# A change to a kernel

A Trainium2 kernel in raw Bass. Each change is traced through the code before it is run; then its result is given, and at the end why.

## The inputs

From the reference program:

~~~python
kernel_name = 'mk_xattn_ffn_d1_seqx_r8_15c625'
~~~

The reference program's inputs, by name, type and shape:

~~~text
x: float32 [64, 128, 128]
ctx_1024: float32 [64, 120, 128]
mask_BxS2_bf0: bool [64, 120]
L0_xattn_wq: float32 [128, 128]
L0_xattn_bq: float32 [128]
L0_xattn_wk: float32 [128, 128]
L0_xattn_bk: float32 [128]
L0_xattn_wv: float32 [128, 128]
L0_xattn_bv: float32 [128]
L0_xattn_wo: float32 [128, 128]
L0_xattn_bo: float32 [128]
L0_ffn_gate_w: float32 [128, 8]
L0_ffn_bias: float32 [8]
L0_ffn_up_w: float32 [8, 128, 512]
L0_ffn_up_b: float32 [8, 512]
L0_ffn_down_w: float32 [8, 512, 128]
L0_ffn_down_b: float32 [8, 128]
L0_ffn_sw_up: float32 [128, 512]
L0_ffn_sb_up: float32 [512]
L0_ffn_sw_down: float32 [512, 128]
L0_ffn_sb_down: float32 [128]
~~~

## The kernel

This version passes the check below. Parts that the changes do not touch are left out, as marked.

~~~python
from contextlib import ExitStack
import numpy as np
import concourse.bass as bass
from concourse import mybir
F32 = mybir.dt.float32
F32R = mybir.dt.float32r
BF16 = mybir.dt.bfloat16
U8 = mybir.dt.uint8
I32 = mybir.dt.int32
ALU = mybir.AluOpType
ACT = mybir.ActivationFunctionType
AX = mybir.AxisListType
NB, LQ, LK, D = 64, 128, 120, 128
NE, FF = 8, 512
GB = 4
NG = NB // GB
T = GB * LQ
TK = GB * LK
BIG = float(2.0 ** 100)
EPS = 1e-5
SCALE = float(1.0 / np.sqrt(8.0))
TOK = NB * LQ
NT = 2 * TOK // T + NE - 1
REGION = TOK + T
XROWS = NE * REGION + (NE - 1) * T
RW = 140
R_W, R_F, R_ID, R_PAD = 128, 136, 137, 138
WW = 2064
W_UPL, W_DNH, W_DNL, W_UPB, W_DNB, W_F, W_OH = 512, 1024, 1536, 2048, 2052, 2053, 2056
TAIL_SLOT = 4.2
PORTIONS = ((0, 2), (2, 4), (4, 6), (6, 8), (8, 10), (10, 12), (12, 14), (14, 15), (15, 16))
NPOR = len(PORTIONS)
PORTION_OF = [p for p, (a, z) in enumerate(PORTIONS) for _ in range(a, z)]
PB = 4 * max(z - a for a, z in PORTIONS)
NRB = 4
EARLY = 6
TILES = ([("shared", n) for n in range(EARLY)] + [("routed", r) for r in range(NT)]
         + [("shared", n) for n in range(EARLY, NG)])
R0 = EARLY
LATE0 = EARLY + NT
FIN0 = LATE0 + 3
NX, NP, RG, NWT, NXT, NWS, NYO, NF = 5, 8, 5, 4, 3, 4, 3, 5
C_ID, C_TRIL, C_PRIO, C_MJ, C_SEL, C_EPS = 0, 128, 256, 264, 268, 272
C_BASE, C_TAU, C_EO, C_REG, C_TOK, C_PAD, C_N = 274, 282, 322, 331, 340, 404, 408
KB = LK // 4
HW = 9
HEAD_AT = (0, 23, 46, 96)
RANK, SCAN = 18, 5
# ... lines 49 to 64 left out
def mask_constants():
    c = np.zeros((4, 32, 4, 128), np.float32)
    key = KB * np.arange(4)[None, :, None] + np.arange(KB)[:, None, None]
    c[:, 0:KB] = np.where(key > np.arange(128), -BIG, 0.0)
    c[:, KB] = 1.0
    one = np.zeros((4, 32, 32), np.float32)
    one[:, 0:KB, 0:KB] = np.eye(KB)
    return c.reshape(128, 512), one.reshape(128, 32)
def stage_order():
    plan = []
    def at(slot, stage, n, i=0):
        time = 7.0 * slot if slot <= 64 else 448 + TAIL_SLOT * (slot - 64)
        plan.append((time, len(plan), stage, n, i))
# ... lines 78 to 124 left out
    for after, stage in ((.1, "x1st"), (.1, "ln2"), (2.0, "rs2"), (3.0, "nb2"), (3.2, "xh2"), (5.0, "x2T"), (6.0, "x2Ts"), (7.0, "router")):
# ... lines 126 to 147 left out
        for (stage, i), after in zip((("er", 0), ("route", 0), ("route", 1), ("route", 2), ("rank", 0), ("place", 0)), steps):
# ... lines 149 to 151 left out
    t0, step = end - 0.5, 1.6
    for ti, (kind, n) in enumerate(TILES):
        def on(k, stage, i=0, ti=ti):
            plan.append((t0 + step * (4 * ti + k), len(plan), stage, ti, i))
# ... lines 156 to 168 left out
        on(8.7, "yT")
        if kind == "routed":
            on(8.8, "yo")
            on(8.9, "send")
        elif ti < FIN0:
            on(8.8, "yo")
    waiting = [n for kind, n in TILES[:FIN0] if kind == "shared"]
    late, f, done = list(range(FIN0, len(TILES))), 0, []
    while waiting or late:
        time = t0 + step * 4 * LATE0 + 27.0 + 4.0 * f
        if late and (not waiting or t0 + step * (4 * late[0] + 8.8) <= time):
            key = ("finT", late.pop(0))
        elif waiting:
            key = ("finE", waiting.pop(0))
        if key[0] == "finT":
            time = max(time, t0 + step * (4 * key[1] + 8.8))
        done.append(time)
        load = done[f - NF + 1] + .45 if f >= NF - 1 else t0 + step * (4 * LATE0 + 9) + .01 * f
        plan.append((load, len(plan), "f_load", f, 0))
        plan.append((time - 1.5, len(plan), "fsum", f, 0))
        plan.append((time, len(plan), *key, 0))
        plan.append((time + .5, len(plan), "out", f, 0))
        f += 1
    return [(s, n, i) for _, _, s, n, i in sorted(plan)]
EMPTIES = {"xT": ("xTs", 1), "k": ("k", 1), "q": ("q", 1), "V": ("V", 1), "A": ("max", 4), "nmT": ("nmTs", 1),
           "B": ("exp", 4), "PV": ("us", 1), "tz": ("norm", 1), "tO": ("oTs", 1), "wo": ("x1", 1), "x2T": ("x2Ts", 1), "router": ("router", 1),
           "rank": ("place", 1), "up": ("gelu", 1), "down": ("ye", 1), "t_xT": ("t_xs", 1), "yT": ("yo", 1), "bo": ("bo", 1), "vis": ("vis", 1)}
def bank_table(order):
    scores, others, table = [(i, None) for i in range(5)], [(i, None) for i in range(5, 8)], {}
    freed_by = {v: k for k, (v, _) in EMPTIES.items()}
    freed_by["finT"] = "yT"
    tiles = False
    def pool(stage):
        return scores if tiles or stage in ("A", "B") else others
    for stage, n, i in [("vis", 0, 0), ("bo", 0, 0)] + order:
        if stage == "up" and not tiles:
            tiles = True
            scores += others
        if stage in EMPTIES and not (stage == "down" and i):
            table[stage, n, i] = [pool(stage).pop(0) for _ in range(EMPTIES[stage][1])]
        if stage in freed_by:
            by_half = stage in ("max", "exp")
            had = (freed_by[stage], n, i // 2 if by_half else i)
            for g, (b, _) in enumerate(table.get(had, [])):
                if not by_half or g // 2 == i % 2:
                    pool(had[0]).append((b, had + (g,)))
    return table
def xattn_moe_kernel(nc, x, ctxT, mask, maskT, wqT, wkT, wvT, woT, bqT, bkT, bvT, bo, gate_w, gbias,
                     up_w, down_w, wtail, sw_up, sb_upT, sw_down, sb_downT, consts, causal, unit, out):
    m_dram = nc.dram_tensor("m_scratch", (NB, LK), BF16, kind="Internal").ap()
    x1_dram = nc.dram_tensor("x1_scratch", (TOK, D), F32, kind="Internal").ap()
    xs_dram = nc.dram_tensor("xs_scratch", (XROWS, RW), F32, kind="Internal").ap()
    y_dram = nc.dram_tensor("y_scratch", (2 * TOK + NT * T, D), F32, kind="Internal").ap()
    w_dram = nc.dram_tensor("w_scratch", (NE * 128, WW), F32, kind="Internal").ap()
    order = stage_order()
    bank_of = bank_table(order)
    fins = [(s, n) for s, n, _ in order if s in ("finT", "finE")]
    fin_of = {key: f for f, key in enumerate(fins)}
    def fin_group(f):
        stage, ti = fins[f]
        return TILES[ti][1] if stage == "finT" else ti
    with ExitStack() as ctx:
        def sb(name, shape, dt=F32):
            return ctx.enter_context(nc.sbuf_tensor(name, shape, dt))
        def sem(name):
            return ctx.enter_context(nc.semaphore(name))
        def f(ap):
            return ap.bitcast(F32)
        banks = [ctx.enter_context(nc.psum_tensor(f"bank{i}", [128, 512], F32)) for i in range(8)]
        con = sb("con", [128, C_N])
        ident = con[:, C_ID:C_ID + 128]
# ... lines 240 to 250 left out
        vis = sb("vis", [128, NB], BF16)
# ... lines 252 to 287 left out
        x2t = sb("x2t", [128, NG, T])
# ... lines 289 to 318 left out
        shb = sb("shb", [128, 8])
# ... lines 320 to 322 left out
        ws_ = [sb(f"ws{i}", [128, 4]) for i in range(NWS)]
        ti_ = [sb(f"ti{i}", [128, 4], I32) for i in range(NWS)]
        second = sb("second", [128, 4])
        place = sb("place", [128, 4])
        am = sb("am", [128, 4])
        ar = sb("ar", [128, 4])
        tiny = sb("tiny", [128, 4])
        gf_ = [sb(f"gf{i}", [128, T]) for i in range(2)]
        ye_ = [sb(f"ye{i}", [128, T]) for i in range(2)]
        xh_ = [sb(f"xh{i}", [128, T], F32R) for i in range(2)]
        xl_ = [sb(f"xl{i}", [128, T], F32R) for i in range(2)]
        gh_ = [sb(f"gh{i}", [128, T], F32R) for i in range(RG)]
        gl_ = [sb(f"gl{i}", [128, T], F32R) for i in range(3)]
        with ExitStack() as attention:
            def asb(name, shape, dt=F32):
                return attention.enter_context(nc.sbuf_tensor(name, shape, dt))
# ... lines 339 to 345 left out
        def room(name, floats, used):
            if floats > used:
                sb(name, [128, floats - used])
        xt_ = [sb(f"xt{i}", [128, 4, RW]) for i in range(NXT)]
        wt_ = [sb("wt0", [128, WW], F32R)]
        fx_ = [sb(f"fx{i}", [128, GB, 128]) for i in range(2)]
        room("room_k", 2 * 16 * (LK + LQ), NXT * 4 * RW + WW + 2 * T)
        yo_ = [sb(f"yo{i}", [128, 4, 128]) for i in range(NYO)]
        fa_ = [sb(f"fa{i}", [128, GB, 128]) for i in range(NF)]
        room("room_v", 2 * 16 * 128, (NYO + NF) * T)
        fx_ += [sb(f"fx{i}", [128, GB, 128]) for i in range(2, NF)]
        fb_ = [sb(f"fb{i}", [128, GB, 128]) for i in range(NF)]
# ... lines 358 to 368 left out
        d_x1 = [sem(f"d_x1_{i}") for i in range(NX)]
# ... lines 370 to 372 left out
        d_y = [sem(f"d_y{i}") for i in range(NYO)]
        d_sc = [sem(f"d_sc{i}") for i in range(NRB)]
        d_t = [sem(f"d_t{i}") for i in range(NXT)]
        d_wt = [sem(f"d_wt{i}") for i in range(NWT)]
        d_f = [sem(f"d_f{i}") for i in range(NF)]
        d_out = [sem(f"d_out{i}") for i in range(NF)]
        p_set, p_tiny, p_vz, p_kb, p_qb, p_rs1, p_rs2, p_xb, p_cut, p_wl, p_lo, p_fs = map(
            sem, ("p_set", "p_tiny", "p_vz", "p_kb", "p_qb", "p_rs1", "p_rs2", "p_xb", "p_cut", "p_wl", "p_lo", "p_fs"))
# ... lines 381 to 386 left out
        v_xl, v_id2, v_wm, v_ws, v_lo, v_ye, v_yo, v_fa, v_fin = map(
            sem, ("v_xl", "v_id2", "v_wm", "v_ws", "v_lo", "v_ye", "v_yo", "v_fa", "v_fin"))
        a_xh1, a_xT, a_K, a_Q, a_V, a_ex, a_U, a_oc, a_oT, a_xh2, a_x2T, a_er, a_wh, a_xh, a_ge, a_hi = map(
            sem, ("a_xh1", "a_xT", "a_K", "a_Q", "a_V", "a_ex", "a_U", "a_oc", "a_oT", "a_xh2", "a_x2T", "a_er", "a_wh", "a_xh", "a_ge", "a_hi"))
        m_vis, m_bo, m_xT, m_K, m_Q, m_V, m_A, m_nT, m_B, m_PV, m_tz, m_tO, m_wo, m_x2T, m_rt, m_rk = map(
            sem, ("m_vis", "m_bo", "m_xT", "m_K", "m_Q", "m_V", "m_A", "m_nT", "m_B", "m_PV", "m_tz", "m_tO", "m_wo", "m_x2T", "m_rt", "m_rk"))
        m_tx, m_up, m_dn, m_yT = map(sem, ("m_tx", "m_up", "m_dn", "m_yT"))
        def scattered(p):
            return 16 * sum(2 * GB * (z - a) for q, (a, z) in enumerate(PORTIONS) if q < p and q % NRB == p % NRB)
        block = ctx.enter_context(nc.Block())
        @block.sync
        def _(e):
            def load_x(n):
                e.dma_start(x_[n % NX][:, :, :], x[GB * n:GB * n + GB].rearrange("b q d -> q b d")).then_inc(d_x[n % NX], 16)
            def load_m(n):
                for g in range(4):
                    e.dma_start(mrow_[n % 2][32 * g + KB:32 * g + KB + 1, :, :, :],
                                m_dram[GB * n:GB * n + GB].rearrange("b (c k) -> b c k", c=4).unsqueeze(0)).then_inc(d_m[n % 2], 16)
            def load_ctx(n):
                e.dma_start(cx_[n % 2][:, :], ctxT[:, TK * n:TK * n + TK]).then_inc(d_cx[n % 2], 16)
# ... lines 407 to 432 left out
            for stage, n, i in order:
# ... lines 434 to 480 left out
                elif stage == "t_load":
# ... lines 482 to 492 left out
                    row = e.value_load(tab[0:1, r:r + 1], min_val=0, max_val=XROWS - T)
                    e.dma_start(xt_[r % NXT][:, :, :], xs_dram[bass.ds(row, T)].rearrange("(p c) w -> p c w", c=4)).then_inc(d_t[r % NXT], 16)
                elif stage == "t_loadw":
                    r = TILES[n][1]
                    if r == 0:
                        e.wait_ge(d_wst, 16 * NE)
                        e.wait_ge(d_wtl, 16)
                        e.wait_ge(a_xh2, GB * NG)
                        for q in range(NX):
                            e.wait_ge(d_x1[q], 16 * ((NG - 1 - q) // NX + 1))
                    if r >= NWT:
                        e.wait_ge(v_ye, n - NWT + 1)
                    row = e.value_load(tab[0:1, NT + r:NT + r + 1], min_val=0, max_val=128 * (NE - 1))
                    e.dma_start(f(wt_[r % NWT][:, :]), w_dram[bass.ds(row, 128)]).then_inc(d_wt[r % NWT], 16)
                elif stage == "f_load":
                    ff, g = n, fin_group(n)
                    if ff == 0:
                        for q in range(NYO):
                            e.wait_ge(d_y[q], 64 * ((NT - 1 - q) // NYO + 1))
                        for r in range(NX):
                            e.wait_ge(d_x1[r], 16 * ((NG - 1 - r) // NX + 1))
                    if ff >= NF:
                        e.wait_ge(d_out[ff % NF], 16 * (ff // NF))
                        e.wait_ge(v_fin, 5 * (ff - NF + 1))
                    for c, dst in enumerate((fa_, fb_)):
                        e.dma_start(dst[ff % NF][:, :, :], y_dram[TOK * c + T * g:TOK * c + T * g + T]
                                    .rearrange("(b q) d -> q b d", b=GB)).then_inc(d_f[ff % NF], 16)
                    e.dma_start(fx_[ff % NF][:, :, :], x1_dram[T * g:T * g + T].rearrange("(b q) d -> q b d", b=GB)).then_inc(d_f[ff % NF], 16)
                elif stage == "out":
                    ff, g = n, fin_group(n)
                    e.wait_ge(v_fin, 5 * (ff + 1))
                    e.dma_start(out[GB * g:GB * g + GB].rearrange("b q d -> q b d"), fx_[ff % NF][:, :, :]).then_inc(d_out[ff % NF], 16)
            for r in range(NF):
                e.wait_ge(d_out[r], 16 * ((NG - 1 - r) // NF + 1))
        @block.scalar
        def _(e):
            e.wait_ge(d_con, 16)
            e.wait_ge(d_small, 160)
            for stage, n, i in order:
# ... lines 532 to 616 left out
                elif stage == "t_xs":
# ... lines 618 to 620 left out
                    if kind == "routed":
                        e.wait_ge(m_tx, r + 1)
                        src = banks[bank_of["t_xT", n, 0][0][0]][:, :]
                    else:
# ... lines 625 to 627 left out
                elif stage == "gelu":
                    e.wait_ge(m_up, k + 1)
                    if k == 0:
                        e.wait_ge(d_sh, 32)
                    if k >= 2:
                        if k - 2 >= 4 * FIN0:
                            e.wait_ge(p_lo, k - 2 - 4 * FIN0 + 1)
                        else:
                            e.wait_ge(v_lo, k - 1)
                    kind, r = TILES[n]
                    bias = f(wt_[r % NWT][:, W_UPB + i:W_UPB + i + 1]) if kind == "routed" else shb[:, i:i + 1]
                    e.activation(gf_[k % 2][:, :], banks[bank_of["up", n, i][0][0]][:, :], ACT.Gelu, bias=bias).then_inc(a_ge, 1)
                elif stage == "hi":
                    e.wait_ge(a_ge, k + 1)
                    if k >= RG:
                        e.wait_ge(m_dn, k - RG + 1)
                    e.activation(gh_[k % RG][:, :], gf_[k % 2][:, :], ACT.Copy).then_inc(a_hi, 1)
        @block.vector
        def _(e):
            def layer_norm_stats(n, src, stats, agg, var, s_st, s_ag, s_ve, s_rs, s_nb):
                e.wait_ge(s_nb, n)
                for b in range(GB):
                    e.bn_stats(stats[:, b, :], src[:, b, :]).then_inc(s_st, 1)
                e.wait_ge(s_st, 4 * (n + 1))
                for b in range(GB):
                    e.bn_aggr(agg[:, b, :], stats[:, b, :]).then_inc(s_ag, 1)
                e.wait_ge(s_ag, 4 * (n + 1))
                e.wait_ge(s_rs, n)
                e.tensor_scalar(var[:, :], agg[:, :, 1], EPS, None, ALU.add).then_inc(s_ve, 1)
# ... lines 657 to 687 left out
            for stage, n, i in order:
# ... lines 689 to 749 left out
                elif stage == "route":
                    a, z = GB * PORTIONS[n][0], GB * PORTIONS[n][1]
                    N = z - a
                    r0 = RANK * n
                    def bc(v):
                        return v[:, 0:N].unsqueeze(2).to_broadcast([128, N, NE])
                    prio = con[:, C_PRIO:C_PRIO + 8].unsqueeze(1).to_broadcast([128, N, NE])
                    S1, S2, EQ, M = s1[:, 0:N, :], s2[:, 0:N, :], eq[:, 0:N, :], Mb[:, 0:N, :]
                    def first_of(at, src, m, pm, hot):
                        e.wait_ge(v_top, r0 + at)
                        e.tensor_reduce(m[:, 0:N], src, AX.X, ALU.max).then_inc(v_top, 1)
                        e.wait_ge(v_top, r0 + at + 1)
                        e.tensor_tensor(EQ, src, bc(m), ALU.is_equal).then_inc(v_top, 1)
                        e.wait_ge(v_top, r0 + at + 2)
                        e.tensor_tensor(EQ, EQ, prio, ALU.mult).then_inc(v_top, 1)
                        e.wait_ge(v_top, r0 + at + 3)
                        e.tensor_reduce(pm[:, 0:N], EQ, AX.X, ALU.max).then_inc(v_top, 1)
                        e.wait_ge(v_top, r0 + at + 4)
                        e.tensor_tensor(oh[:, hot, 0:N, :], EQ, bc(pm), ALU.is_equal).then_inc(v_top, 1)
# ... lines 769 to 799 left out
                elif stage == "place":
                    a, z = GB * PORTIONS[n][0], GB * PORTIONS[n][1]
                    N = z - a
# ... lines 803 to 869 left out
                elif stage == "t_w":
                    r = TILES[n][1]
                    e.wait_ge(d_t[r % NXT], 16 * (r // NXT + 1))
                    e.wait_ge(d_wt[r % NWT], 16 * (r // NWT + 1))
                    e.wait_ge(v_ws, r)
                    e.tensor_tensor(wtmp[:, :, :], xt_[r % NXT][:, :, R_W:R_W + 8],
                                    f(wt_[r % NWT][:, W_OH:W_OH + 8]).unsqueeze(1).to_broadcast([128, 4, NE]), ALU.mult).then_inc(v_wm, 1)
                    e.tensor_scalar(second[:, :], xt_[r % NXT][:, :, R_F], f(wt_[r % NWT][:, W_F:W_F + 1]), float(TOK),
                                    ALU.not_equal, ALU.mult).then_inc(v_wm, 1)
                    e.scalar_tensor_tensor(out=place[:, :], in0=xt_[r % NXT][:, :, R_PAD], scalar=float(T * r), in1=xt_[r % NXT][:, :, R_ID],
                                           op0=ALU.mult, op1=ALU.add).then_inc(v_wm, 1)
                    e.wait_ge(v_wm, 3 * (r + 1))
                    if r >= NWS:
                        e.wait_ge(v_yo, R0 + r - NWS + 1)
                        e.wait_ge(d_y[(r - NWS) % NYO], 64 * ((r - NWS) // NYO + 1))
                    e.tensor_tensor(ti_[r % NWS][:, :], place[:, :], second[:, :], ALU.add).then_inc(v_id2, 1)
                    e.tensor_reduce(ws_[r % NWS][:, :], wtmp[:, :, :], AX.X, ALU.add).then_inc(v_ws, 1)
                elif stage == "lo" and n < FIN0:
                    e.wait_ge(a_hi, k + 1)
                    if k == 3:
                        e.wait_ge(m_B, 4 * NB)
                    if k >= RG:
                        e.wait_ge(m_dn, k - RG + 1)
                    e.tensor_tensor(gl_[k % RG][:, :], gf_[k % 2][:, :], f(gh_[k % RG][:, :]), ALU.subtract).then_inc(v_lo, 1)
                elif stage == "ye":
                    kind, r = TILES[n]
                    bk = banks[bank_of["down", n, 0][0][0]]
                    e.wait_ge(m_dn, 4 * (n + 1))
                    if n > 1:
                        e.wait_ge(m_yT, n - 1)
                    if kind == "routed":
                        e.tensor_scalar(ye_[n % 2][:, :], bk[:, :], f(wt_[r % NWT][:, W_DNB:W_DNB + 1]), None, ALU.add).then_inc(v_ye, 1)
                    else:
                        e.tensor_scalar(ye_[n % 2][:, :], bk[:, :], shb[:, 4:5], 0.1, ALU.add, ALU.mult).then_inc(v_ye, 1)
                elif stage == "yo":
                    kind, r = TILES[n]
                    bk = banks[bank_of["yT", n, 0][0][0]][:, :].rearrange("p (c h) -> p c h", c=4)
                    e.wait_ge(m_yT, n + 1)
                    if kind == "routed":
                        if r == 0:
                            e.wait_ge(m_PV, NB)
                        if r >= NYO:
                            e.wait_ge(d_y[r % NYO], 64 * (r // NYO))
                        e.wait_ge(v_ws, r + 1)
                        e.tensor_tensor(yo_[r % NYO][:, :, :], bk, ws_[r % NWS][:, :].unsqueeze(2).to_broadcast([128, 4, 128]), ALU.mult).then_inc(v_yo, 1)
                    else:
                        e.tensor_copy(x2t[:, r, :].rearrange("p (c h) -> p c h", c=4), bk).then_inc(v_yo, 1)
                elif stage in ("finT", "finE"):
                    ff = fin_of[stage, n]
                    fa, fx = fa_[ff % NF], fx_[ff % NF]
                    e.wait_ge(p_fs, ff + 1)
                    e.wait_ge(d_f[ff % NF], 48 * (ff // NF + 1))
                    if stage == "finT":
                        e.wait_ge(m_yT, n + 1)
                        own = banks[bank_of["yT", n, 0][0][0]][:, :].rearrange("p (c h) -> p c h", c=4)
                    else:
                        own = x2t[:, fin_group(ff), :].rearrange("p (c h) -> p c h", c=4)
                    e.tensor_tensor(fa[:, :, :], own, fa[:, :, :], ALU.add).then_inc(v_fa, 1)
                    e.wait_ge(v_fa, ff + 1)
                    e.wait_ge(v_fin, 5 * ff)
                    e.tensor_reduce(am[:, :], fa[:, :, :], AX.X, ALU.max, apply_absolute_value=True).then_inc(v_fin, 1)
                    e.wait_ge(v_fin, 5 * ff + 1)
                    e.wait_ge(p_tiny, 1)
                    e.tensor_tensor(am[:, :], am[:, :], tiny[:, :], ALU.add).then_inc(v_fin, 1)
                    e.wait_ge(v_fin, 5 * ff + 2)
                    e.reciprocal(ar[:, :], am[:, :]).then_inc(v_fin, 1)
                    e.wait_ge(v_fin, 5 * ff + 3)
                    e.tensor_tensor(fa[:, :, :], fa[:, :, :], ar[:, :].unsqueeze(2).to_broadcast([128, GB, 128]), ALU.mult).then_inc(v_fin, 1)
                    e.wait_ge(v_fin, 5 * ff + 4)
                    e.tensor_tensor(fx[:, :, :], fa[:, :, :], fx[:, :, :], ALU.add).then_inc(v_fin, 1)
        @block.gpsimd
        def _(e):
            e.memset(onesb[:, :], 1.0).then_inc(p_set, 1)
            e.memset(nhalf[:, :], -0.5).then_inc(p_set, 1)
            e.memset(tiny[:, :], 1e-6).then_inc(p_tiny, 1)
            e.memset(padc[:, :, :], 0.0).then_inc(p_set, 1)
            e.wait_ge(p_set, 3)
            e.memset(padc[:, :, R_F:R_F + 1], -1.0).then_inc(p_set, 1)
            e.memset(padc[:, :, R_PAD:R_PAD + 1], 1.0).then_inc(p_set, 1)
            e.memset(cA[:, 0:4], 0.0).then_inc(p_set, 1)
            e.memset(cB[:, 0:4], 0.0).then_inc(p_set, 1)
            e.memset(cum[:, 0:1], 0.0).then_inc(p_set, 1)
            e.memset(cum[:, NE + 1:NE + 2], 1e6).then_inc(p_set, 1)
            for i in range(2):
                e.memset(kblk_[i][:, :, :, :], 0.0).then_inc(p_kb, 1)
            for i in range(2):
                e.memset(vm_[i][:, :, :, :], 0.0).then_inc(p_vz, 1)
                e.wait_ge(p_vz, 2 * i + 1)
                e.memset(vm_[i][:, :, :, :].rearrange("p b g (j s) -> p (b g j) s", s=32)[:, :, 8:9], 1.0).then_inc(p_vz, 1)
# ... lines 959 to 962 left out
            for stage, n, i in order:
# ... lines 964 to 993 left out
                elif stage == "scatter":
# ... lines 995 to 1002 left out
                    for c in range(2):
                        e.indirect_dma_start(xs_dram, bass.IndirectOffsetOnAxis(ap=idx[:, c, i:i + 1], axis=0), rows[:, i, :],
                                             None).then_inc(d_sc[n % NRB], 16)
                elif stage == "send":
                    r = TILES[n][1]
                    e.wait_ge(v_yo, n + 1)
                    e.wait_ge(v_id2, r + 1)
                    for c in range(4):
                        e.indirect_dma_start(y_dram, bass.IndirectOffsetOnAxis(ap=ti_[r % NWS][:, c:c + 1], axis=0),
                                             yo_[r % NYO][:, c, :], None).then_inc(d_y[r % NYO], 16)
                elif stage == "fsum":
                    ff = n
                    e.wait_ge(d_f[ff % NF], 48 * (ff // NF + 1))
                    e.tensor_tensor(fa_[ff % NF][:, :, :], fa_[ff % NF][:, :, :], fb_[ff % NF][:, :, :], ALU.add).then_inc(p_fs, 1)
                elif stage == "lo" and n >= FIN0:
                    e.wait_ge(a_hi, k + 1)
                    if k >= RG:
                        e.wait_ge(m_dn, k - RG + 1)
                    e.tensor_tensor(gl_[k % RG][:, :], gf_[k % 2][:, :], f(gh_[k % RG][:, :]), ALU.subtract).then_inc(p_lo, 1)
        @block.tensor
        def _(e):
            def emptied(had):
                if had is None:
                    return
                stage, n, i, g = had
                t = GB * n + i
                if stage == "vis":
                    e.wait_ge(v_poi, 2)
                elif stage == "bo":
                    e.wait_ge(v_bob, 1)
                elif stage == "xT":
                    e.wait_ge(a_xT, n + 1)
                elif stage == "k":
                    e.wait_ge(a_K, n + 1)
                elif stage == "q":
                    e.wait_ge(a_Q, n + 1)
                elif stage == "V":
                    e.wait_ge(a_V, n + 1)
                elif stage == "A":
                    e.wait_ge(v_mx, 4 * t + g + 1)
                elif stage == "nmT":
                    e.wait_ge(v_nT, n + 1)
                elif stage == "B":
                    e.wait_ge(a_ex, 4 * t + g + 1)
                elif stage == "PV":
                    e.wait_ge(a_U, t + 1)
                elif stage == "tz":
                    e.wait_ge(v_on, t + 1)
                elif stage == "tO":
                    e.wait_ge(a_oT, t + 1)
                elif stage == "wo":
                    e.wait_ge(v_x1, t + 1)
                elif stage == "x2T":
                    e.wait_ge(a_x2T, n + 1)
                elif stage == "router":
                    e.wait_ge(v_z, n + 1)
                elif stage == "rank":
                    e.wait_ge(v_pos, SCAN * n + 2)
                elif stage == "up":
                    e.wait_ge(a_ge, 4 * n + i + 1)
                elif stage == "down":
                    e.wait_ge(v_ye, n + 1)
                elif stage == "t_xT":
                    e.wait_ge(v_xl, n + 1)
                elif stage == "yT" and n < FIN0:
                    e.wait_ge(v_yo, n + 1)
                elif stage == "yT":
                    e.wait_ge(v_fa, fin_of["finT", n] + 1)
            def take(stage, n, i):
                (b, had), = bank_of[stage, n, i]
                emptied(had)
                return banks[b]
            bk = take("vis", 0, 0)
            e.wait_ge(v_vis, 1)
            e.wait_ge(v_id, 1)
            e.wait_ge(p_set, 1)
            e.matmul(bk[:, 0:64], trilb[0:LK, :], vis[0:LK, :], start=True, stop=True)
            e.matmul(bk[:, 64:128], onesb[0:LK, :], vis[0:LK, :], start=True, stop=True, skip_group_check=True).then_inc(m_vis, 1)
            bk = take("bo", 0, 0)
            e.wait_ge(d_small, 160)
            e.matmul(bk[:, 0:128], bv[:, 0:1].to_broadcast([128, 128]), wo[:, :], start=True, stop=True).then_inc(m_bo, 1)
            e.wait_ge(d_con, 16)
            for stage, n, i in order:
# ... lines 1086 to 1187 left out
                elif stage == "rank":
                    bk = take(stage, n, i)
                    N = GB * (PORTIONS[n][1] - PORTIONS[n][0])
                    M = Mb[:, 0:N, :].rearrange("p b e -> p (b e)")
# ... lines 1192 to 1204 left out
                elif stage == "up":
# ... lines 1206 to 1212 left out
                    if k == 0:
                        e.wait_ge(p_wl, 2 * (NE + 1))
                    xh, xl = xh_[n % 2][:, :], xl_[n % 2][:, :]
                    e.matmul(bk[:, :], w[:, 128 * i:128 * i + 128], xh, start=True, stop=False)
                    e.matmul(bk[:, :], w[:, 128 * i:128 * i + 128], xl, start=False, stop=False)
                    e.matmul(bk[:, :], w[:, W_UPL + 128 * i:W_UPL + 128 * i + 128], xh, start=False, stop=True).then_inc(m_up, 1)
                elif stage == "down":
                    kind, r = TILES[n]
                    bk = take(stage, n, i) if i == 0 else bk_down
                    bk_down = bk
                    w = wt_[r % NWT] if kind == "routed" else wsh
                    e.wait_ge(a_hi, k + 1)
                    if n >= FIN0:
                        e.wait_ge(p_lo, k + 1 - 4 * FIN0)
                    else:
                        e.wait_ge(v_lo, k + 1)
                    h, l = gh_[k % RG][:, :], gl_[k % RG][:, :]
                    e.matmul(bk[:, :], w[:, W_DNH + 128 * i:W_DNH + 128 * i + 128], h, start=(i == 0), stop=False)
                    e.matmul(bk[:, :], w[:, W_DNL + 128 * i:W_DNL + 128 * i + 128], h, start=False, stop=False)
                    e.matmul(bk[:, :], w[:, W_DNH + 128 * i:W_DNH + 128 * i + 128], l, start=False, stop=(i == 3)).then_inc(m_dn, 1)
                elif stage == "yT":
                    bk = take(stage, n, i)
                    e.wait_ge(v_ye, n + 1)
                    for c in range(4):
                        ins = e.transpose(bk[:, 128 * c:128 * c + 128], ye_[n % 2][:, 128 * c:128 * c + 128], ident)
                    ins.then_inc(m_yT, 1)
def kernel(**inputs):
    import concourse.bacc as bacc
    from concourse.bass_utils import run_bass_kernel_spmd
    def a(name):
        return np.asarray(inputs[name])
    def c(v):
        return np.ascontiguousarray(v)
    mask = c(a("mask_BxS2_bf0")).view(np.uint8)
    wtail = np.zeros((NE, 128, WW - W_UPB), np.float32)
    wtail[:, :, 0:4] = a("L0_ffn_up_b").reshape(NE, 4, 128).transpose(0, 2, 1)
    wtail[:, :, 4] = a("L0_ffn_down_b")
    wtail[:, :, W_F - W_UPB] = 8.0 - np.arange(NE)[:, None]
    wtail[:, :, W_OH - W_UPB:W_OH - W_UPB + NE] = np.eye(NE)[:, None, :]
    by_head = np.arange(128).reshape(4, 4, 8).transpose(0, 2, 1).reshape(128)
    arrays = {
        "x": c(a("x")),
        "ctxT": c(a("ctx_1024").transpose(2, 0, 1).reshape(D, NB * LK)),
        "mask": mask.view(np.int32),
        "maskT": c(mask.T).view(np.int32),
        "wqT": c(a("L0_xattn_wq").T[:, by_head]),
        "wkT": c(a("L0_xattn_wk").T[:, by_head]),
        "wvT": c(a("L0_xattn_wv").T),
        "woT": c(a("L0_xattn_wo").T),
        "bqT": c(a("L0_xattn_bq")[by_head].reshape(128, 1)),
        "bkT": c(a("L0_xattn_bk")[by_head].reshape(128, 1)),
        "bvT": c(a("L0_xattn_bv").reshape(128, 1)),
        "bo": c(a("L0_xattn_bo")),
        "gate_w": c(a("L0_ffn_gate_w")),
        "gbias": c(a("L0_ffn_bias")),
        "up_w": c(a("L0_ffn_up_w")),
        "down_w": c(a("L0_ffn_down_w").reshape(NE, 4, 128, D).transpose(0, 2, 1, 3).reshape(NE, 128, FF)),
        "wtail": wtail.reshape(NE * 128, WW - W_UPB),
        "sw_up": c(a("L0_ffn_sw_up")),
        "sb_upT": c(a("L0_ffn_sb_up").reshape(4, 128).T),
        "sw_down": c(a("L0_ffn_sw_down").reshape(4, 128, D).transpose(1, 0, 2).reshape(128, FF)),
        "sb_downT": c(a("L0_ffn_sb_down").reshape(128, 1)),
        "consts": constants(),
        "causal": mask_constants()[0],
        "unit": mask_constants()[1],
    }
    nc = bacc.Bacc("TRN2", target_bir_lowering=False, num_devices=1)
    feeds, args = {}, []
    for name, v in arrays.items():
        feeds[f"in_{name}"] = v
        args.append(nc.dram_tensor(f"in_{name}", v.shape, mybir.dt.from_np(v.dtype), kind="ExternalInput").ap())
    args.append(nc.dram_tensor("out_0", (NB, LQ, D), F32, kind="ExternalOutput").ap())
    xattn_moe_kernel(nc, *args)
    r = run_bass_kernel_spmd(nc, [feeds], core_ids=[0])
    return r.results[0]["out_0"]
~~~

## The check

Each version is built for the chip and then run in the instruction-level simulator with its race detector on. The run must end, and the outputs must be finite and agree with the reference within bounds. A version can fail by a data race, a semaphore race, a deadlock, NaN or inf, wrong values, a read of memory that it has not written, or a refusal by the build. The simulator fills memory that was never written with NaN and refuses most reads of bytes that still belong to an earlier tile.

## Change 1, to the kernel above

~~~diff
--- before.py
+++ after.py
@@ -38,7 +38,8 @@
          + [("shared", n) for n in range(EARLY, NG)])
 R0 = EARLY
 LATE0 = EARLY + NT
-FIN0 = LATE0 + 3
+FINS = [ti for ti, (kind, _) in enumerate(TILES) if kind == "shared"]
+FIN_FROM, FIN_STEP, FIN_STEP_LAST = 20.0, 3.6, 2.6
 NX, NP, RG, NWT, NXT, NWS, NYO, NF = 5, 8, 5, 4, 3, 4, 3, 5
 C_ID, C_TRIL, C_PRIO, C_MJ, C_SEL, C_EPS = 0, 128, 256, 264, 268, 272
 C_BASE, C_TAU, C_EO, C_REG, C_TOK, C_PAD, C_N = 274, 282, 322, 331, 340, 404, 408
@@ -166,37 +167,28 @@
             on(c + 1.4, "lo", c)
             on(c + 4.1, "down", c)
         on(7.6, "ye")
-        on(8.7, "yT")
         if kind == "routed":
+            on(8.7, "yT")
             on(8.8, "yo")
             on(8.9, "send")
-        elif ti < FIN0:
-            on(8.8, "yo")
-    waiting = [n for kind, n in TILES[:FIN0] if kind == "shared"]
-    late, f, done = list(range(FIN0, len(TILES))), 0, []
-    while waiting or late:
-        time = t0 + step * 4 * LATE0 + 27.0 + 4.0 * f
-        if late and (not waiting or t0 + step * (4 * late[0] + 8.8) <= time):
-            key = ("finT", late.pop(0))
-        elif waiting:
-            key = ("finE", waiting.pop(0))
-        if key[0] == "finT":
-            time = max(time, t0 + step * (4 * key[1] + 8.8))
+    done, last = [], t0 + step * 4 * len(TILES)
+    for f, ti in enumerate(FINS):
+        time = done[-1] + (FIN_STEP if done[-1] < last else FIN_STEP_LAST) if f else t0 + step * 4 * LATE0 + FIN_FROM
+        time = max(time, t0 + step * (4 * ti + 9.0))
         done.append(time)
-        load = done[f - NF + 1] + .45 if f >= NF - 1 else t0 + step * (4 * LATE0 + 9) + .01 * f
+        load = done[f - NF] + .55 if f >= NF else t0 + step * (4 * LATE0 + 9) + .01 * f
+        plan.append((load if f >= NF else load - 20, len(plan), "f_x", f, 0))
         plan.append((load, len(plan), "f_load", f, 0))
-        plan.append((time - 1.5, len(plan), "fsum", f, 0))
-        plan.append((time, len(plan), *key, 0))
+        plan.append((time - .4, len(plan), "sum", f, 0))
+        plan.append((time, len(plan), "fin", f, 0))
         plan.append((time + .5, len(plan), "out", f, 0))
-        f += 1
     return [(s, n, i) for _, _, s, n, i in sorted(plan)]
 EMPTIES = {"xT": ("xTs", 1), "k": ("k", 1), "q": ("q", 1), "V": ("V", 1), "A": ("max", 4), "nmT": ("nmTs", 1),
            "B": ("exp", 4), "PV": ("us", 1), "tz": ("norm", 1), "tO": ("oTs", 1), "wo": ("x1", 1), "x2T": ("x2Ts", 1), "router": ("router", 1),
-           "rank": ("place", 1), "up": ("gelu", 1), "down": ("ye", 1), "t_xT": ("t_xs", 1), "yT": ("yo", 1), "bo": ("bo", 1), "vis": ("vis", 1)}
+           "rank": ("place", 1), "up": ("gelu", 1), "down": ("ye", 1), "t_xT": ("t_xs", 1), "yT": ("yo", 1), "sum": ("fin", 1), "bo": ("bo", 1), "vis": ("vis", 1)}
 def bank_table(order):
     scores, others, table = [(i, None) for i in range(5)], [(i, None) for i in range(5, 8)], {}
     freed_by = {v: k for k, (v, _) in EMPTIES.items()}
-    freed_by["finT"] = "yT"
     tiles = False
     def pool(stage):
         return scores if tiles or stage in ("A", "B") else others
@@ -222,11 +214,8 @@
     w_dram = nc.dram_tensor("w_scratch", (NE * 128, WW), F32, kind="Internal").ap()
     order = stage_order()
     bank_of = bank_table(order)
-    fins = [(s, n) for s, n, _ in order if s in ("finT", "finE")]
-    fin_of = {key: f for f, key in enumerate(fins)}
     def fin_group(f):
-        stage, ti = fins[f]
-        return TILES[ti][1] if stage == "finT" else ti
+        return TILES[FINS[f]][1]
     with ExitStack() as ctx:
         def sb(name, shape, dt=F32):
             return ctx.enter_context(nc.sbuf_tensor(name, shape, dt))
@@ -326,7 +315,6 @@
         place = sb("place", [128, 4])
         am = sb("am", [128, 4])
         ar = sb("ar", [128, 4])
-        tiny = sb("tiny", [128, 4])
         gf_ = [sb(f"gf{i}", [128, T]) for i in range(2)]
         ye_ = [sb(f"ye{i}", [128, T]) for i in range(2)]
         xh_ = [sb(f"xh{i}", [128, T], F32R) for i in range(2)]
@@ -376,21 +364,21 @@
         d_wt = [sem(f"d_wt{i}") for i in range(NWT)]
         d_f = [sem(f"d_f{i}") for i in range(NF)]
         d_out = [sem(f"d_out{i}") for i in range(NF)]
-        p_set, p_tiny, p_vz, p_kb, p_qb, p_rs1, p_rs2, p_xb, p_cut, p_wl, p_lo, p_fs = map(
-            sem, ("p_set", "p_tiny", "p_vz", "p_kb", "p_qb", "p_rs1", "p_rs2", "p_xb", "p_cut", "p_wl", "p_lo", "p_fs"))
+        p_set, p_vz, p_kb, p_qb, p_rs1, p_rs2, p_xb, p_cut, p_wl = map(
+            sem, ("p_set", "p_vz", "p_kb", "p_qb", "p_rs1", "p_rs2", "p_xb", "p_cut", "p_wl"))
         v_set, v_id, v_bob, v_km, v_vis, v_poi = map(sem, ("v_set", "v_id", "v_bob", "v_km", "v_vis", "v_poi"))
         v_st1, v_ag1, v_ve1, v_nb1, v_st2, v_ag2, v_ve2, v_nb2 = map(
             sem, ("v_st1", "v_ag1", "v_ve1", "v_nb1", "v_st2", "v_ag2", "v_ve2", "v_nb2"))
         v_mx, v_nh, v_nm, v_nT, v_rc, v_on, v_x1, v_z = map(
             sem, ("v_mx", "v_nh", "v_nm", "v_nT", "v_rc", "v_on", "v_x1", "v_z"))
         v_top, v_pos, v_idx, v_pad, v_bar, v_tab = map(sem, ("v_top", "v_pos", "v_idx", "v_pad", "v_bar", "v_tab"))
-        v_xl, v_id2, v_wm, v_ws, v_lo, v_ye, v_yo, v_fa, v_fin = map(
-            sem, ("v_xl", "v_id2", "v_wm", "v_ws", "v_lo", "v_ye", "v_yo", "v_fa", "v_fin"))
+        v_xl, v_id2, v_wm, v_ws, v_lo, v_ye, v_yo, v_fin = map(
+            sem, ("v_xl", "v_id2", "v_wm", "v_ws", "v_lo", "v_ye", "v_yo", "v_fin"))
         a_xh1, a_xT, a_K, a_Q, a_V, a_ex, a_U, a_oc, a_oT, a_xh2, a_x2T, a_er, a_wh, a_xh, a_ge, a_hi = map(
             sem, ("a_xh1", "a_xT", "a_K", "a_Q", "a_V", "a_ex", "a_U", "a_oc", "a_oT", "a_xh2", "a_x2T", "a_er", "a_wh", "a_xh", "a_ge", "a_hi"))
         m_vis, m_bo, m_xT, m_K, m_Q, m_V, m_A, m_nT, m_B, m_PV, m_tz, m_tO, m_wo, m_x2T, m_rt, m_rk = map(
             sem, ("m_vis", "m_bo", "m_xT", "m_K", "m_Q", "m_V", "m_A", "m_nT", "m_B", "m_PV", "m_tz", "m_tO", "m_wo", "m_x2T", "m_rt", "m_rk"))
-        m_tx, m_up, m_dn, m_yT = map(sem, ("m_tx", "m_up", "m_dn", "m_yT"))
+        m_tx, m_up, m_dn, m_yT, m_fs = map(sem, ("m_tx", "m_up", "m_dn", "m_yT", "m_fs"))
         def scattered(p):
             return 16 * sum(2 * GB * (z - a) for q, (a, z) in enumerate(PORTIONS) if q < p and q % NRB == p % NRB)
         block = ctx.enter_context(nc.Block())
@@ -504,23 +492,28 @@
                         e.wait_ge(v_ye, n - NWT + 1)
                     row = e.value_load(tab[0:1, NT + r:NT + r + 1], min_val=0, max_val=128 * (NE - 1))
                     e.dma_start(f(wt_[r % NWT][:, :]), w_dram[bass.ds(row, 128)]).then_inc(d_wt[r % NWT], 16)
+                elif stage == "f_x":
+                    ff, g = n, fin_group(n)
+                    if ff == 0:
+                        e.wait_ge(d_t[(NT - 1) % NXT], 16 * ((NT - 1) // NXT + 1))
+                        for r in range(NX):
+                            e.wait_ge(d_x1[r], 16 * ((NG - 1 - r) // NX + 1))
+                    if ff >= NF:
+                        e.wait_ge(d_out[ff % NF], 16 * (ff // NF))
+                    e.dma_start(fx_[ff % NF][:, :, :], x1_dram[T * g:T * g + T].rearrange("(b q) d -> q b d", b=GB)).then_inc(d_f[ff % NF], 16)
                 elif stage == "f_load":
                     ff, g = n, fin_group(n)
                     if ff == 0:
                         for q in range(NYO):
                             e.wait_ge(d_y[q], 64 * ((NT - 1 - q) // NYO + 1))
-                        for r in range(NX):
-                            e.wait_ge(d_x1[r], 16 * ((NG - 1 - r) // NX + 1))
                     if ff >= NF:
-                        e.wait_ge(d_out[ff % NF], 16 * (ff // NF))
-                        e.wait_ge(v_fin, 5 * (ff - NF + 1))
+                        e.wait_ge(m_fs, ff - NF + 1)
                     for c, dst in enumerate((fa_, fb_)):
                         e.dma_start(dst[ff % NF][:, :, :], y_dram[TOK * c + T * g:TOK * c + T * g + T]
                                     .rearrange("(b q) d -> q b d", b=GB)).then_inc(d_f[ff % NF], 16)
-                    e.dma_start(fx_[ff % NF][:, :, :], x1_dram[T * g:T * g + T].rearrange("(b q) d -> q b d", b=GB)).then_inc(d_f[ff % NF], 16)
                 elif stage == "out":
                     ff, g = n, fin_group(n)
-                    e.wait_ge(v_fin, 5 * (ff + 1))
+                    e.wait_ge(v_fin, 7 * (ff + 1))
                     e.dma_start(out[GB * g:GB * g + GB].rearrange("b q d -> q b d"), fx_[ff % NF][:, :, :]).then_inc(d_out[ff % NF], 16)
             for r in range(NF):
                 e.wait_ge(d_out[r], 16 * ((NG - 1 - r) // NF + 1))
@@ -630,10 +623,7 @@
                     if k == 0:
                         e.wait_ge(d_sh, 32)
                     if k >= 2:
-                        if k - 2 >= 4 * FIN0:
-                            e.wait_ge(p_lo, k - 2 - 4 * FIN0 + 1)
-                        else:
-                            e.wait_ge(v_lo, k - 1)
+                        e.wait_ge(v_lo, k - 1)
                     kind, r = TILES[n]
                     bias = f(wt_[r % NWT][:, W_UPB + i:W_UPB + i + 1]) if kind == "routed" else shb[:, i:i + 1]
                     e.activation(gf_[k % 2][:, :], banks[bank_of["up", n, i][0][0]][:, :], ACT.Gelu, bias=bias).then_inc(a_ge, 1)
@@ -880,11 +870,11 @@
                                            op0=ALU.mult, op1=ALU.add).then_inc(v_wm, 1)
                     e.wait_ge(v_wm, 3 * (r + 1))
                     if r >= NWS:
-                        e.wait_ge(v_yo, R0 + r - NWS + 1)
+                        e.wait_ge(v_yo, r - NWS + 1)
                         e.wait_ge(d_y[(r - NWS) % NYO], 64 * ((r - NWS) // NYO + 1))
                     e.tensor_tensor(ti_[r % NWS][:, :], place[:, :], second[:, :], ALU.add).then_inc(v_id2, 1)
                     e.tensor_reduce(ws_[r % NWS][:, :], wtmp[:, :, :], AX.X, ALU.add).then_inc(v_ws, 1)
-                elif stage == "lo" and n < FIN0:
+                elif stage == "lo":
                     e.wait_ge(a_hi, k + 1)
                     if k == 3:
                         e.wait_ge(m_B, 4 * NB)
@@ -895,53 +885,41 @@
                     kind, r = TILES[n]
                     bk = banks[bank_of["down", n, 0][0][0]]
                     e.wait_ge(m_dn, 4 * (n + 1))
-                    if n > 1:
-                        e.wait_ge(m_yT, n - 1)
                     if kind == "routed":
-                        e.tensor_scalar(ye_[n % 2][:, :], bk[:, :], f(wt_[r % NWT][:, W_DNB:W_DNB + 1]), None, ALU.add).then_inc(v_ye, 1)
+                        if r > 1:
+                            e.wait_ge(m_yT, r - 1)
+                        e.tensor_scalar(ye_[r % 2][:, :], bk[:, :], f(wt_[r % NWT][:, W_DNB:W_DNB + 1]), None, ALU.add).then_inc(v_ye, 1)
                     else:
-                        e.tensor_scalar(ye_[n % 2][:, :], bk[:, :], shb[:, 4:5], 0.1, ALU.add, ALU.mult).then_inc(v_ye, 1)
+                        e.tensor_scalar(x2t[:, r, :], bk[:, :], shb[:, 4:5], 0.1, ALU.add, ALU.mult).then_inc(v_ye, 1)
                 elif stage == "yo":
-                    kind, r = TILES[n]
+                    r = TILES[n][1]
                     bk = banks[bank_of["yT", n, 0][0][0]][:, :].rearrange("p (c h) -> p c h", c=4)
-                    e.wait_ge(m_yT, n + 1)
-                    if kind == "routed":
-                        if r == 0:
-                            e.wait_ge(m_PV, NB)
-                        if r >= NYO:
-                            e.wait_ge(d_y[r % NYO], 64 * (r // NYO))
-                        e.wait_ge(v_ws, r + 1)
-                        e.tensor_tensor(yo_[r % NYO][:, :, :], bk, ws_[r % NWS][:, :].unsqueeze(2).to_broadcast([128, 4, 128]), ALU.mult).then_inc(v_yo, 1)
-                    else:
-                        e.tensor_copy(x2t[:, r, :].rearrange("p (c h) -> p c h", c=4), bk).then_inc(v_yo, 1)
-                elif stage in ("finT", "finE"):
-                    ff = fin_of[stage, n]
-                    fa, fx = fa_[ff % NF], fx_[ff % NF]
-                    e.wait_ge(p_fs, ff + 1)
-                    e.wait_ge(d_f[ff % NF], 48 * (ff // NF + 1))
-                    if stage == "finT":
-                        e.wait_ge(m_yT, n + 1)
-                        own = banks[bank_of["yT", n, 0][0][0]][:, :].rearrange("p (c h) -> p c h", c=4)
-                    else:
-                        own = x2t[:, fin_group(ff), :].rearrange("p (c h) -> p c h", c=4)
-                    e.tensor_tensor(fa[:, :, :], own, fa[:, :, :], ALU.add).then_inc(v_fa, 1)
-                    e.wait_ge(v_fa, ff + 1)
-                    e.wait_ge(v_fin, 5 * ff)
-                    e.tensor_reduce(am[:, :], fa[:, :, :], AX.X, ALU.max, apply_absolute_value=True).then_inc(v_fin, 1)
-                    e.wait_ge(v_fin, 5 * ff + 1)
-                    e.wait_ge(p_tiny, 1)
-                    e.tensor_tensor(am[:, :], am[:, :], tiny[:, :], ALU.add).then_inc(v_fin, 1)
-                    e.wait_ge(v_fin, 5 * ff + 2)
+                    e.wait_ge(m_yT, r + 1)
+                    if r == 0:
+                        e.wait_ge(m_PV, NB)
+                    if r >= NYO:
+                        e.wait_ge(d_y[r % NYO], 64 * (r // NYO))
+                    e.wait_ge(v_ws, r + 1)
+                    e.tensor_tensor(yo_[r % NYO][:, :, :], bk, ws_[r % NWS][:, :].unsqueeze(2).to_broadcast([128, 4, 128]), ALU.mult).then_inc(v_yo, 1)
+                elif stage == "fin":
+                    ff = n
+                    bk = banks[bank_of["sum", n, 0][0][0]][:, :].rearrange("p (b h) -> p b h", b=GB)
+                    fx = fx_[ff % NF]
+                    e.wait_ge(m_fs, ff + 1)
+                    e.wait_ge(v_fin, 7 * ff)
+                    e.tensor_reduce(am[:, :], bk, AX.X, ALU.max, apply_absolute_value=True).then_inc(v_fin, 1)
+                    e.wait_ge(v_fin, 7 * ff + 1)
+                    e.tensor_scalar(am[:, :], am[:, :], 1e-6, None, ALU.add).then_inc(v_fin, 1)
+                    e.wait_ge(v_fin, 7 * ff + 2)
                     e.reciprocal(ar[:, :], am[:, :]).then_inc(v_fin, 1)
-                    e.wait_ge(v_fin, 5 * ff + 3)
-                    e.tensor_tensor(fa[:, :, :], fa[:, :, :], ar[:, :].unsqueeze(2).to_broadcast([128, GB, 128]), ALU.mult).then_inc(v_fin, 1)
-                    e.wait_ge(v_fin, 5 * ff + 4)
-                    e.tensor_tensor(fx[:, :, :], fa[:, :, :], fx[:, :, :], ALU.add).then_inc(v_fin, 1)
+                    e.wait_ge(v_fin, 7 * ff + 3)
+                    for b in range(GB):
+                        e.scalar_tensor_tensor(out=fx[:, b, :], in0=bk[:, b, :], scalar=ar[:, b:b + 1], in1=fx[:, b, :],
+                                               op0=ALU.mult, op1=ALU.add).then_inc(v_fin, 1)
         @block.gpsimd
         def _(e):
             e.memset(onesb[:, :], 1.0).then_inc(p_set, 1)
             e.memset(nhalf[:, :], -0.5).then_inc(p_set, 1)
-            e.memset(tiny[:, :], 1e-6).then_inc(p_tiny, 1)
             e.memset(padc[:, :, :], 0.0).then_inc(p_set, 1)
             e.wait_ge(p_set, 3)
             e.memset(padc[:, :, R_F:R_F + 1], -1.0).then_inc(p_set, 1)
@@ -1005,20 +983,11 @@
                                              None).then_inc(d_sc[n % NRB], 16)
                 elif stage == "send":
                     r = TILES[n][1]
-                    e.wait_ge(v_yo, n + 1)
+                    e.wait_ge(v_yo, r + 1)
                     e.wait_ge(v_id2, r + 1)
                     for c in range(4):
                         e.indirect_dma_start(y_dram, bass.IndirectOffsetOnAxis(ap=ti_[r % NWS][:, c:c + 1], axis=0),
                                              yo_[r % NYO][:, c, :], None).then_inc(d_y[r % NYO], 16)
-                elif stage == "fsum":
-                    ff = n
-                    e.wait_ge(d_f[ff % NF], 48 * (ff // NF + 1))
-                    e.tensor_tensor(fa_[ff % NF][:, :, :], fa_[ff % NF][:, :, :], fb_[ff % NF][:, :, :], ALU.add).then_inc(p_fs, 1)
-                elif stage == "lo" and n >= FIN0:
-                    e.wait_ge(a_hi, k + 1)
-                    if k >= RG:
-                        e.wait_ge(m_dn, k - RG + 1)
-                    e.tensor_tensor(gl_[k % RG][:, :], gf_[k % 2][:, :], f(gh_[k % RG][:, :]), ALU.subtract).then_inc(p_lo, 1)
         @block.tensor
         def _(e):
             def emptied(had):
@@ -1064,10 +1033,10 @@
                     e.wait_ge(v_ye, n + 1)
                 elif stage == "t_xT":
                     e.wait_ge(v_xl, n + 1)
-                elif stage == "yT" and n < FIN0:
-                    e.wait_ge(v_yo, n + 1)
                 elif stage == "yT":
-                    e.wait_ge(v_fa, fin_of["finT", n] + 1)
+                    e.wait_ge(v_yo, TILES[n][1] + 1)
+                elif stage == "sum":
+                    e.wait_ge(v_fin, 7 * (n + 1))
             def take(stage, n, i):
                 (b, had), = bank_of[stage, n, i]
                 emptied(had)
@@ -1222,20 +1191,29 @@
                     bk_down = bk
                     w = wt_[r % NWT] if kind == "routed" else wsh
                     e.wait_ge(a_hi, k + 1)
-                    if n >= FIN0:
-                        e.wait_ge(p_lo, k + 1 - 4 * FIN0)
-                    else:
-                        e.wait_ge(v_lo, k + 1)
+                    e.wait_ge(v_lo, k + 1)
                     h, l = gh_[k % RG][:, :], gl_[k % RG][:, :]
                     e.matmul(bk[:, :], w[:, W_DNH + 128 * i:W_DNH + 128 * i + 128], h, start=(i == 0), stop=False)
                     e.matmul(bk[:, :], w[:, W_DNL + 128 * i:W_DNL + 128 * i + 128], h, start=False, stop=False)
                     e.matmul(bk[:, :], w[:, W_DNH + 128 * i:W_DNH + 128 * i + 128], l, start=False, stop=(i == 3)).then_inc(m_dn, 1)
                 elif stage == "yT":
                     bk = take(stage, n, i)
+                    r = TILES[n][1]
                     e.wait_ge(v_ye, n + 1)
                     for c in range(4):
-                        ins = e.transpose(bk[:, 128 * c:128 * c + 128], ye_[n % 2][:, 128 * c:128 * c + 128], ident)
+                        ins = e.transpose(bk[:, 128 * c:128 * c + 128], ye_[r % 2][:, 128 * c:128 * c + 128], ident)
                     ins.then_inc(m_yT, 1)
+                elif stage == "sum":
+                    bk = take(stage, n, i)
+                    own = x2t[:, fin_group(n), :]
+                    e.wait_ge(v_ye, FINS[n] + 1)
+                    e.wait_ge(d_f[n % NF], 48 * (n // NF + 1))
+                    e.matmul(bk[:, :], ident, fa_[n % NF][:, :, :].rearrange("p b h -> p (b h)"), start=True, stop=False, skip_group_check=True)
+                    e.matmul(bk[:, :], ident, fb_[n % NF][:, :, :].rearrange("p b h -> p (b h)"), start=False, stop=False, skip_group_check=True)
+                    for b in range(GB):
+                        ins = e.matmul(bk[:, 128 * b:128 * b + 128], own[:, 128 * b:128 * b + 128], ident, start=False, stop=(b == GB - 1),
+                                       skip_group_check=True)
+                    ins.then_inc(m_fs, 1)
 def kernel(**inputs):
     import concourse.bacc as bacc
     from concourse.bass_utils import run_bass_kernel_spmd
~~~

### Trace

1. Hunks in order.
 - Constants: `FIN0` goes; `FINS`, `FIN_FROM`, `FIN_STEP`, `FIN_STEP_LAST` come.
 - `stage_order`: `yT`, `yo`, `send` for routed tiles only; final stages become `f_x`, `f_load`, `sum`, `fin`, `out`.
 - `EMPTIES`/`bank_table`: `sum` takes one bank, freed by `fin`; the `finT` entry goes.
 - `fin_group` maps through `FINS`.
 - `tiny` and semaphores `p_tiny`, `p_lo`, `p_fs`, `v_fa` go; `m_fs` comes.
 - SP: `fx_` load split off as `f_x`; `f_load` waits `m_fs`; `out` waits 7 per group.
 - ACT gelu: only `v_lo`.
 - DVE: `t_w` count, `lo` for all tiles, `ye` to `ye_[r % 2]` or `x2t`, `yo` routed only, new `fin`.
 - Pool: `send` count, `fsum` and late `lo` removed.
 - PE: `emptied`, `down` waits, `yT` slot, new `sum`.

2. Sizes. NT = 32+7 = 39. TILES = 6 shared + 39 routed + 10 shared = 55. FINS = 0..5, 45..54, sixteen entries = NG. `TILES[FINS[f]][1]` is f for each: tile 5 gives 5, tile 45 gives 6, tile 54 gives 15. Every output group is written once.

3. Counts of `v_yo` and `m_yT`. Both now rise only for routed tiles. `yo` waits `m_yT` r+1; `send` waits `v_yo` r+1; `t_w` waits r-NWS+1 (r=4: 1, r=38: 35); `emptied` for yT waits `TILES[n][1] + 1`. `ye_[r % 2]` needs yT of r-2 complete, count r-1, which is `e.wait_ge(m_yT, r - 1)`: r=2 waits 1, r=38 waits 37. All printed users agree. Whether an omitted line (482 to 492, say) uses these counts, the print does not show.

4. `v_ye` still rises once per tile, so yT's n+1, down's bank release n+1 and the weight wait n-NWT+1 keep their meaning.

5. Could `ye` overwrite `x2t[:, r, :]` while it is read? Readers are the router matmul, and the xh/xl split of that shared tile. `e.wait_ge(m_dn, 4 * (n + 1))` follows up, which consumes xh and xl, and PE matmuls complete in issue order, so the earlier router matmul is complete too. The up waits for xh and xl lie in omitted lines, but the old `yo` write leaned on the same PE chain: its `m_yT` also only came after that up. The write for tiles 48..54 is new in kind, same chain.

6. `lo` all on DVE. k = 4n+i; gelu waits `v_lo` k-1, which is lo of k-2 complete, matching `gf_[k % 2]`. down waits k+1. lo waits `m_dn` k-RG+1. The last is k=219: gelu waits 218, down 220. No mixture of engines remains.

7. Schedule positions, relative to t0, with LATE0=45. First fin: 1.6*180+20 = 308; sum 307.6; f_load 302.4; f_x 282.4. The last routed send is at 1.6*(176+8.9) = 295.84, before f_load 0. The last t_load must come before up of tile 44, at about 281.6 for offset 0, so it precedes f_x 0 in SP order, though its exact offset is omitted. For sum f: `time >= step*(4*ti+9)`, so sum sits at offset 8.75 of its tile, after ye at 7.6. For f=5: f_x and f_load at done[0]+.55 come after out 0 at done[0]+.5; their equal time is broken by `len(plan)`, f_x first. Every wait of these final stages points to an earlier stage in the shared order, so no cycle appears among them.

8. Early `f_x`: what else lives under `fx_`? fx0 and fx1 lie after xt and wt0 in the former K/Q area (1680+2064+1024 = 4768 of 7936 floats); fx2..4 lie past the V area (4096 floats, exactly yo and fa). Could attention still use them? f_x 0 waits all `d_x1[r]`; the x1 store of each group follows the x1 sum, hence wo, oT, norm, PV, exp and the score matmuls. Q, K, exp and V consumers for every group are therefore finished. It also waits `d_t[2]` at 16*13 = 208: r = 2,5,..,38 is thirteen loads, correct. f_x 1..4 are behind these waits on SP. The read of `x1_dram` is closed by the same `d_x1`.

9. `d_f`: per slot per use 3 DMAs = 48. sum waits 48 for f=0..4, 96 for 5..9, 192 for f=15. Can use 2 increments satisfy wait 1? f_x 5 waits `d_out[0]` 16, after v_fin 7, after m_fs 1, after PE passed its wait. f_load 5 waits `m_fs` 1 as well. Full multiples only, so an early share cannot pass the wait.

10. `sum` operands. ident is F32 [128,128]; fa/fb F32 flattened to 512 columns, one bank. Orientation: ident.T @ fa = fa, [q, (b h)]. own block is [h, q]; `lhsT=own block, rhs=ident` gives [q, h], placed in columns 128b: token (b q) order as x2t. The old path transposed the same blocks. start=True on the first covers the whole bank, so bits are set in all 512 columns; fb adds, four blocks add. Does a missing stop on blocks 0..2 matter? last_mm has no observable effect by the Trainium skill's PSUM page, and `skip_group_check=True` is given on each; the builder's handling is otherwise not shown. 0 times NaN: y rows [0, 2*TOK) are all written by sends for each token's two choices before f_load 0 (waits `d_y`: 13 uses per slot, 832), so no NaN enters.

11. PE reads own after `v_ye` FINS[f]+1; nothing writes that slot later. fa/fb overwrite for ff≥5 follows `m_fs` ff-4, fired by the last matmul in order. Removing `fsum` takes its Pool wait on `d_f`; sum holds that wait now.

12. `fin`: one PSUM input plus SBUF fx in `scalar_tensor_tensor`, allowed. Increments: reduce, add, reciprocal, four = 7. Waits 7f, +1, +2, +3 guard am and ar. `fx` arrival reaches DVE through d_f, PE, m_fs. `emptied("sum")` waits 7(n+1); out waits 7(f+1). `am + 1e-6` by immediate replaces tiny, same value. In-place fx is elementwise at equal addresses; four blocks are disjoint.

13. Removed `p_tiny` leaves `p_set` at 3 before `wait_ge(p_set, 3)`: onesb, nhalf, padc. Bank supply: after tiles begin eight banks; in flight at once are a couple of up, one down, one t_xT, one yT, one sum. The pool does not empty.

14. Weighing. No fault follows from the printed lines. The riskiest new accesses are the early fx load into former attention memory, closed by the `d_x1` waits in f_x 0, and the shared-tile `ye` write into `x2t`, closed by `m_dn`. Residual risk is an omitted user of the changed counts and the open-group read of `sum`'s bank. The forecast is that the version passes.

Verdict before the run: it passes the check (chance of passing: 84 in 100).

### Result

The version passed the check.

## Why change 1 passed

A near version deadlocked:

~~~text
DeadlockException: Deadlock detected!
simulate(): machine quiescent with 29 timeline(s) still parked — deadlock:
  Core 0: SP waits for an instruction of its own.
  Core 0: SP is stuck at I-1902 (DMACopy, kernel.py:503): d_out0 (Sem149) is 0 and must be >= 16. SP I-1907 (DMACopy, kernel.py:517) would add 16, but comes 3 instructions after this wait, on the same engine; 3 more instructions would add to it.
  Core 0: DVE is stuck at I-9405 (EventSemaphore, just before kernel.py:910): m_fs (Sem235) is 5 and must be >= 6. PE I-18949 (Matmult, kernel.py:1214) would add 1, but comes 5 instructions after I-18944, where PE is stuck; 10 more instructions would add to it.
[cut]
~~~

From that version to this one:

~~~diff
--- before.py
+++ after.py
@@ -177,5 +177,5 @@
         time = max(time, t0 + step * (4 * ti + 9.0))
         done.append(time)
-        load = done[f - NF] + .45 if f >= NF else t0 + step * (4 * LATE0 + 9) + .01 * f
+        load = done[f - NF] + .55 if f >= NF else t0 + step * (4 * LATE0 + 9) + .01 * f
         plan.append((load if f >= NF else load - 20, len(plan), "f_x", f, 0))
         plan.append((load, len(plan), "f_load", f, 0))
~~~

The most fragile place is the SP queue order once five `fx_` slots are reused. `f_x` for group 5 waits for `d_out[0]` at 16, and only SP's own `out` stages raise that semaphore, group 0's first. SP issues in plan order, so `out` 0 must come first.

`out` is planned at `time + .5`. The reload is planned at `done[f - NF] + .55`, which is 0.05 later, so `out` 0 precedes `f_x` 5. At equal times `len(plan)` puts `f_x` before `f_load`.

The near version used `.45`, which put `f_x` 5 before `out` 0. Its message shows this: SP is stuck with `d_out0` at 0 and needing 16, while SP I-1907, which would add 16, comes later on the same engine. Groups 0 to 4 had been summed (`m_fs` is 5). `sum` 5 could not get its loads, and DVE waited for `m_fs` 6. PE's own wait is cut from the message; it is likely the `d_f[0]` wait for 96.

The deciding rule comes from the code and the message: an in-order queue must not wait for an increment that only its own later instruction makes. The old kernel also used `.45`, but there the load index was `done[f - NF + 1]`, one whole group later, so its `out` had already been issued.

On a chip. No chip run of this version is shown, and a pass in the simulator leaves that open.

The trace in hindsight. Step 7 decided it: it set `done[0]+.55` against `out` 0 at `done[0]+.5` and noted the tie-break by `len(plan)`. Recounted, the numbers hold: 39 routed tiles, 282.4, 302.4 and 295.84, thirteen loads for 208, 832 on `d_y`, 192 on `d_f`. Step 7 speaks only for the waits of the final stages, and it places `t_load` without its exact offset, which the print omits. Step 3 leaves omitted users of the changed counts open. Step 13's statement that the pool does not empty is an estimate, not a walk of `bank_table`. The pass settles for the simulator these counts, the bank supply and the matmuls with `skip_group_check=True` in step 10.

To carry over. When a reload and the store that frees its slot share one in-order DMA queue, and plan times set their order, compare the two times for the first reused slot: the store must be issued before the reload's wait.
